# A change to a kernel

A Trainium2 kernel in raw Bass for eight cores. Each change is traced through the code before it is run; then its result is given, and at the end why.

## The inputs

From the reference program:

~~~python
kernel_name = 'mk_seq_preln_d1_jaxref_2048_523892'
def setup_inputs(seed: int = 0):
    np.random.seed(seed)
    _w = jnp.asarray
    def _L0_attn_setup():
        import jax, jax.numpy as jnp
        import numpy as np
        DIM = 2048
        N_HEAD = 16
        HEAD_DIM = DIM // N_HEAD
        key = jax.random.key(seed)
        k1, k2, k3 = jax.random.split(key, 3)
        B, N = (8, 4096)
        x = jax.random.normal(k1, (B, N, DIM), dtype=jnp.float32)
        w_qkv = jax.random.normal(k2, (3 * DIM, DIM), dtype=jnp.float32) * DIM ** (-0.5)
        w_proj = jax.random.normal(k3, (DIM, DIM), dtype=jnp.float32) * DIM ** (-0.5)
        return {'x': x, 'w_qkv': w_qkv, 'w_proj': w_proj}
    _L0_attn_in = _L0_attn_setup()
    def _L0_ffn_setup():
        import jax, jax.numpy as jnp
        import numpy as np
        LHS_BITS = 8
        RHS_BITS = 8
        def fake_quant(x, bits, axes):
            qmax = 2.0 ** (bits - 1) - 1.0
            amax = jnp.max(jnp.abs(x), axis=axes, keepdims=True)
            scale = jnp.where(amax > 0, amax / qmax, jnp.ones_like(amax))
            q = jnp.clip(jnp.round(x / scale), -qmax, qmax) * scale
            return x + jax.lax.stop_gradient(q - x)
        key = jax.random.key(seed)
        k1, k2, k3 = jax.random.split(key, 3)
        B, S, D, F = (4, 2048, 2048, 2048)
        x = jax.random.normal(k1, (B, S, D), dtype=jnp.float32)
        kernel = jax.random.normal(k2, (D, F), dtype=jnp.float32) * (1.0 / np.sqrt(D))
        bias = jax.random.normal(k3, (F,), dtype=jnp.float32) * 0.02
        return {'x': x, 'kernel': kernel, 'bias': bias}
    _L0_ffn_in = _L0_ffn_setup()
    _d = {
        "L0_attn_x": _L0_attn_in["x"],
        "L0_attn_w_qkv": _L0_attn_in["w_qkv"],
        "L0_attn_w_proj": _L0_attn_in["w_proj"],
        "L0_ffn_kernel": _L0_ffn_in["kernel"],
        "L0_ffn_bias": _L0_ffn_in["bias"],
    }
    _x0 = _d["L0_attn_x"]
    _d["L0_attn_x"] = jax.random.normal(jax.random.fold_in(jax.random.key(seed), 1), (1, 8192, 2048), dtype=_x0.dtype)
    del _x0
    return _d
~~~

## The kernel

This version passes the check below. Parts that the changes do not touch are left out, as marked.

~~~python
import numpy as np
import ml_dtypes
import concourse.bass as bass
import concourse.mybir as mybir
from concourse.bass_utils import run_bass_kernel_spmd
BF = ml_dtypes.bfloat16
F32 = mybir.dt.float32
BF16 = mybir.dt.bfloat16
I16 = mybir.dt.int16
AF = mybir.ActivationFunctionType
ALU = mybir.AluOpType
AX = mybir.AxisListType
NL, D, H, HD, E = 1024, 2048, 16, 128, 6144
NT, NC, NE, NG = 8, 16, 48, 32
SCALE = float(HD) ** -0.5
EPS = 1e-5
GUARD = 1e-30
Q = 1.0 / 127.0
MAGIC = 12582912.0
NW = 6
HEADE = 4
TAILE = NW
PREP0, PREPN = 8, 4
VT = 6
JOBS = ([(e, 0) for e in range(HEADE)] + [(e, 1) for e in range(HEADE)]
        + [(e, h) for e in range(HEADE, NE - TAILE) for h in range(2)]
        + [(e, 0) for e in range(NE - TAILE, NE)]
        + [(e, 1) for e in range(NE - TAILE, NE)])
NJ = len(JOBS)
JIDX = {jb: j for j, jb in enumerate(JOBS)}
NQ = NJ - TAILE
P0 = TAILE
Y0 = P0 + 32
NS = Y0 + 32
YORD = ([(k, u) for u in range(4) for k in range(2)]
        + [(k, u) for k in range(2, NT) for u in range(4)])
YIDX = {ku: y for y, ku in enumerate(YORD)}
L0, LP = P0 + 5, 6
LASTF = ((0, 2), (2, 3), (3, 4))
LASTC = ((1536, 1792), (1792, 2048), (0, 512), (512, 1024), (1024, 1536))
WP_WITH = {20: (0, 0), 23: (0, 1), 26: (1, 0), 29: (1, 1), 41: (0, 2), 42: (0, 3),
           43: (1, 2), 44: (1, 3), 45: (2, 0), 46: (2, 1), 47: (2, 2)}
SLOTB = (0, 1, 5)
def _qbank(j):
    if j == 10:
        return 5
    if j >= NQ:
        return SLOTB[(j - NQ) % 3]
    return j % 5 if j < NQ - 10 else j % 3
QBANK = [_qbank(j) for j in range(NJ)]
QPREV = [max([i for i in range(j) if QBANK[i] == QBANK[j]], default=None)
         for j in range(NJ)]
def build_program():
    nc = bass.Bass("TRN2", target_bir_lowering=False)
    d_xatt = nc.dram_tensor("x_att", [NL, D], F32, kind="ExternalInput").ap()
    d_xres = nc.dram_tensor("x_res", [NL, D], F32, kind="ExternalInput").ap()
    d_wqkv = nc.dram_tensor("wqkv", [128 * NE, D], F32, kind="ExternalInput").ap()
    d_wp = nc.dram_tensor("wp", [512, 8192], F32, kind="ExternalInput").ap()
    d_wk = nc.dram_tensor("wk", [D, D], F32, kind="ExternalInput").ap()
    d_bias = nc.dram_tensor("bias", [1, D], F32, kind="ExternalInput").ap()
    d_ident = nc.dram_tensor("ident", [128, 128], BF16, kind="ExternalInput").ap()
    d_neg = nc.dram_tensor("neg", [128, 128], BF16, kind="ExternalInput").ap()
    d_out = nc.dram_tensor("out", [NL, D], F32, kind="ExternalOutput").ap()
    d_kq = nc.dram_tensor("kq_spill", [512, 8192], BF16).ap()
    d_bq = nc.dram_tensor("bq_spill", [1, D], F32).ap()
    BASE = 16640
    def A(name, shape, dt, offset):
        return nc.alloc_sbuf_tensor_at(name, shape, dt, offset=BASE + offset)
    aT = A("aT", [128, 16384], BF16, offset=0)
    qT = A("qT", [128, 16384], BF16, offset=32768)
    kT = A("kT", [128, 16384], BF16, offset=65536)
    vT = A("vT", [128, 16384], BF16, offset=98304)
    wpq = [A(f"wpq{u}", [128, 8192], BF16,
             offset=131072 + 16384 * u) for u in range(4)]
    wqb = [A(f"wqb{i}", [128, 2048], BF16, offset=180224 + 4096 * i)
           for i in range(NW)]
    Ebuf = [A(f"Ebuf{i}", [128, 512], BF16, offset=204800 + 1024 * i)
            for i in range(2)]
# ... lines 79 to 83 left out
    xbuf = [A(f"xbuf{t}", [128, 2048], F32,
              offset=(131072 + 8192 * t) if t < 6 else (65536 + 8192 * (t - 6)))
            for t in range(NT)]
    abuf = [A(f"abuf{i}", [128, 2048], BF16, offset=81920 + 4096 * i)
# ... lines 88 to 105 left out
    kq = [A(f"kq{u}", [128, 8192], BF16,
            offset=16384 if u == 0 else 131072 + 16384 * (u - 1))
          for u in range(4)]
    V8 = [A(f"V8{i}", [128, 2048], BF16, offset=4096 * i) for i in range(2)]
# ... lines 110 to 112 left out
    tt = [A(f"tt{i}", [128, 2048], F32,
            offset=180224 + 8192 * i if i < 2 else 200704) for i in range(3)]
    def cc(i, n=1):
        return cols[:, i:i + n]
    C_BN = [0, 24]
    C_BN2 = [48, 72]
    C_MV = [96 + 2 * t for t in range(8)]
    C_RS = [112 + t for t in range(8)]
    C_NB = [120 + t for t in range(8)]
    C_KA, C_KS, C_KR = 128, 129, 130
    C_NM = [164, 168]
    C_DEN = [180, 184]
    C_RD = [188, 192]
    C_MV2 = [196 + 2 * t for t in range(8)]
    C_NMU = [212 + t for t in range(8)]
    C_RS2 = [220 + t for t in range(8)]
    C_AM = [228 + t for t in range(8)]
    C_SC = [287 + t for t in range(8)]
    C_RR = [244 + t for t in range(8)]
    C_SX = [252 + t for t in range(8)]
    C_YM = [260, 262]
    C_SY = [268 + t for t in range(8)]
    C_RY = [276 + t for t in range(8)]
    C_EPS = 284
    C_NHALF = 285
    pF = [nc.alloc_psum_tensor(f"pF{i}", [128, 512], F32) for i in range(6)]
    pH = [nc.alloc_psum_tensor(f"pH{i}", [128, 1024], BF16) for i in range(2)]
    sems, cnt = {}, {}
    def S_(name):
        if name not in sems:
            sems[name] = nc.semaphore(name).__enter__()
            cnt[name] = 0
        return sems[name]
    def inc(instr, name, k=1):
        h = S_(name)
        instr.then_inc(h, k)
        cnt[name] += k
        return (name, cnt[name])
    def wt(eng, handle):
        eng.wait_ge(S_(handle[0]), handle[1])
    def xr_half(b, h):
        c0 = 8192 * h + 1024 * b
        return xr[:, c0:c0 + 1024]
    def xr_quarter(b, u):
        c0 = 8192 * (u // 2) + 1024 * b + 512 * (u % 2)
        return xr[:, c0:c0 + 512]
    def xr_cols(b, c0, c1):
        o = 8192 * (c0 // 1024) + 1024 * b + c0 % 1024
        return xr[:, o:o + c1 - c0]
    def xr_tile(b):
        return xr.rearrange("p (h b c) -> p b h c", h=2, b=8)[:, b, :, :]
    def y_int(k):
        return yI[:, 2048 * k:2048 * (k + 1)]
    def halves(tile):
        return tile.rearrange("p (h c) -> p h c", h=2)
    def qkv_dst(e, h):
        T = (qT, kT, vT)[e // 16]
        return T.rearrange("p (x i t) -> p i x t", x=512, i=16, t=2)[
            :, e % 16, 256 * h:256 * h + 256, :]
    def qkv_src(j):
        return pF[QBANK[j]][:, :].rearrange("p (x t) -> p x t", x=256, t=2)
    def at_dst(t, hb):
        n0 = 128 * (t % 4)
        return aT.rearrange("p (h c n) -> p h c n", h=2, c=NC)[
            :, t // 4, 8 * hb:8 * hb + 8, n0:n0 + 128]
    def piece_dst(t, i):
        n0 = 128 * (t % 4) + 32 * i
        return aT.rearrange("p (h c n) -> p h c n", h=2, c=NC)[:, 1, :, n0:n0 + 32]
    def piece_cols(t):
        c0 = 96 + 32 * (t - VT)
        m2 = hst[:, c0:c0 + 8].rearrange("p (i k) -> p i k", i=4)
        return c0, m2, hst[:, c0 + 8:c0 + 12], hst[:, c0 + 12:c0 + 16]
    def wait_job_evac(eng, j):
        if j % 2 == 0:
            eng.wait_ge(S_("qEvV"), j // 2 + 1)
        else:
            eng.wait_ge(S_("qEvS"), j // 2 + 1)
    with nc.Block() as blk:
        @blk.sync
        def _(sync):
# ... lines 193 to 219 left out
            def v_transpose(b):
                if b == 0:
                    sync.wait_ge(S_("qEvV"), NQ // 2)
                    sync.wait_ge(S_("qEvS"), NQ // 2)
                elif b == 4:
                    sync.wait_ge(S_("qEvV"), NJ // 2)
                    sync.wait_ge(S_("qEvS"), NJ // 2)
                if b >= 2:
                    sync.wait_ge(S_("tO"), 4 * b - 4)
                inc(sync.dma_start_transpose(
                    V8[b % 2].rearrange("p (c n) -> p c n", c=NC),
                    vT[:, 2048 * b:2048 * (b + 1)]), f"vT{b}", 16)
            def l_transpose(b):
                sync.wait_ge(S_("lQ"), 2 * b + 2)
                inc(sync.dma_start_transpose(
                    xqT[:, 2048 * b:2048 * (b + 1)].rearrange(
                        "p (c n) -> p c n", c=NC), qx[:, :]), f"lT{b}", 16)
            def kq_load(u):
                if u == 0:
                    sync.wait_ge(S_("kSp0"), 128)
                    sync.wait_ge(S_("kSp1"), 128)
                    sync.wait_ge(S_("qMM"), NJ)
                else:
                    sync.wait_ge(S_("pMM"), 28 + u)
                inc(sync.dma_start(kq[u][:, :], d_kq[128 * u:128 * (u + 1), :]),
                    f"kqL{u}", 16)
            def out_store(k):
                sync.wait_ge(S_("yR"), k + 1)
                if k == NT - 2:
                    sync.wait_ge(S_("yRg"), 1)
                inc(sync.dma_start(
                    d_out[128 * k:128 * (k + 1), :].rearrange(
                        "p (h c) -> p h c", h=2), xr_tile(k)), "oS", 16)
# ... lines 253 to 256 left out
            v_transpose(5)
            v_transpose(6)
            l_transpose(1)
            v_transpose(7)
            l_transpose(2)
            sync.wait_ge(S_("tO"), NG)
            sync.wait_ge(S_("bSt"), 16)
            inc(sync.dma_start(bqb[:, :], d_bq.partition_broadcast(128)),
                "bqL", 16)
            kq_load(1)
            l_transpose(3)
            kq_load(2)
            kq_load(3)
            l_transpose(4)
            out_store(0)
            l_transpose(5)
            out_store(1)
            l_transpose(6)
            out_store(2)
            out_store(3)
            l_transpose(7)
            for k in range(4, NT - 1):
                out_store(k)
            k = NT - 1
            for i, (c0, c1) in enumerate(LASTC):
                sync.wait_ge(S_("yRq"), i + 1)
                inc(sync.dma_start(
                    d_out[128 * k:128 * (k + 1), c0:c1],
                    xr_cols(k, c0, c1)), "oS", 16)
            sync.wait_ge(S_("oS"), 16 * (NT + 4))
        @blk.gpsimd
        def _(g):
            def wq_load(e):
                inc(g.dma_start(wqb[e % NW][:, :],
                                d_wqkv[128 * e:128 * (e + 1), :]),
                    f"wL{e % NW}", 16)
            def wp_load(u, i):
                inc(g.dma_start(wpq[u][:, 2048 * i:2048 * (i + 1)],
                                d_wp[128 * u:128 * (u + 1),
                                     2048 * i:2048 * (i + 1)]),
                    f"wpL{u}", 16)
            def rstd(t):
                g.wait_ge(S_("aVar"), t + 1)
                h = inc(g.tensor_tensor(cc(C_RS[t]), cc(C_MV[t] + 1), cc(C_NHALF),
                                        ALU.pow), "aRs")
                if t < 4:
                    wt(g, h)
                    g.wait_ge(S_("aMu"), t + 1)
                    inc(g.tensor_tensor(cc(C_NB[t]), cc(C_NB[t]), cc(C_RS[t]),
                                        ALU.mult), "aRs")
            def rstd4(t):
                g.wait_ge(S_("aVar"), t + 1)
                _, m2, rs, nb = piece_cols(t)
                h = inc(g.tensor_tensor(rs, m2[:, :, 1],
                                        cc(C_NHALF).broadcast_to([128, 4]),
                                        ALU.pow), "aRs4")
                wt(g, h)
                inc(g.tensor_tensor(nb, m2[:, :, 0], rs, ALU.mult), "aRs4")
            g.wait_ge(S_("vNh"), 1)
            rstd(0)
            for e in range(NE):
                if e < 5:
                    g.wait_ge(S_(f"xL{e + 1}"), 16)
                if e >= NW:
                    g.wait_ge(S_("qMM"), JIDX[(e - NW, 1)] + 1)
                wq_load(e)
                if e < 5:
                    rstd(e + 1)
                if e == 5:
                    rstd4(6)
                    rstd4(7)
                if e == 41:
                    g.wait_ge(S_("kSp0"), 128)
                    g.wait_ge(S_("kSp1"), 128)
                if e in WP_WITH:
                    wp_load(*WP_WITH[e])
            def norm(n):
                g.wait_ge(S_("vRc"), n + 1)
                e3 = Ebuf[n % 2].rearrange("p (j n) -> p j n", j=4)
                rb = cc(C_RD[n % 2], 4).unsqueeze(2).broadcast_to([128, 4, 128])
                inc(g.tensor_tensor(e3, e3, rb, ALU.mult), "gNm")
            wp_load(2, 3)
            for n in range(NG):
                norm(n)
                if n < 4:
                    g.wait_ge(S_("qMM"), JIDX[(NE - TAILE + n, 1)] + 1)
                    wp_load(3, n)
            k = NT - 2
            g.wait_ge(S_("yZ"), k + 1)
            h1 = xr_half(k, 1)
            h = inc(g.tensor_scalar(tt[k % 3][:, 1024:2048], y_int(k)[:, 1024:2048],
                                    cc(C_SY[k]), None, ALU.mult), "gS")
            wt(g, h)
            inc(g.tensor_tensor(h1, h1, tt[k % 3][:, 1024:2048], ALU.add), "yRg")
        @blk.scalar
        def _(s):
            def norm(t):
                s.wait_ge(S_("aRs"), 2 * t + 2)
                inc(s.activation(abuf[t % 4][:, :], xbuf[t][:, :], AF.Identity,
                                 bias=cc(C_NB[t]), scale=cc(C_RS[t])), "aN")
            def norm4(t):
                s.wait_ge(S_("aRs4"), 2 * (t - VT) + 2)
                s.wait_ge(S_("aT"), 2 * (t - 3))
                _, _, rs, nb = piece_cols(t)
                for i in range(4):
                    cs = slice(512 * i, 512 * (i + 1))
                    inc(s.activation(abuf[t % 4][:, cs], xbuf[t][:, cs], AF.Identity,
                                     bias=nb[:, i:i + 1], scale=rs[:, i:i + 1]), "aN4")
            def at_evac(t):
                s.wait_ge(S_("aT"), 2 * t + 2)
                src = pH[1][:, :].rearrange("p (c n) -> p c n", c=8)
                inc(s.copy(at_dst(t, 1), src), "aEvS")
            def q_evac(j):
                e, h = JOBS[j]
                s.wait_ge(S_("qMM"), j + 1)
                if e == 16:
                    s.wait_ge(S_("bSt"), 16)
                if e < 16:
                    inc(s.activation(qkv_dst(e, h), qkv_src(j), AF.Copy,
                                     scale=SCALE), "qEvS" if j % 2 else "qEvV")
                else:
                    inc(s.copy(qkv_dst(e, h), qkv_src(j)), "qEvS")
            def k_round(ft):
                s.wait_ge(S_("kSc"), ft + 1)
                if ft >= 1:
                    s.wait_ge(S_("kQ"), ft)
                inc(s.activation(wkz.rearrange("p (c n) -> p c n", c=NC),
                                 wkf[ft % 2].rearrange("p (n c) -> p c n", c=NC),
                                 AF.Copy, bias=MAGIC), "kZ")
            def exps(g):
                s.wait_ge(S_("vMx"), g + 1)
                if g >= 2:
                    s.wait_ge(S_("vTr"), g - 1)
                for j in range(4):
                    cs = slice(128 * j, 128 * (j + 1))
                    i = s.activation(Ebuf[g % 2][:, cs], pF[3 + g % 2][:, cs],
                                     AF.Exp, bias=cc(C_NM[g % 2] + j),
                                     accum_out=cc(C_DEN[g % 2] + j))
                inc(i, "sEx")
            def mask(g):
                if g == 0:
                    s.wait_ge(S_("cN"), 16)
                    s.wait_ge(S_("qEvV"), (NQ - 10) // 2)
                if g >= 2:
                    s.wait_ge(S_("sEx"), g - 1)
                inc(s.copy(pF[3 + g % 2].rearrange("p (j n) -> p j n", j=4),
                           neg[:, :].unsqueeze(1).broadcast_to([128, 4, 128])), "sMk")
            def xres_load(b):
                s.wait_ge(S_("tS"), 4 * b + 4)
                s.wait_ge(S_(f"vT{b}"), 16)
                inc(s.dma_start(
                    xr_tile(b), d_xres[128 * b:128 * (b + 1), :].rearrange(
                        "p (h c) -> p h c", h=2)), f"xrL{b}", 16)
            def st_evac(g):
                s.wait_ge(S_("tO"), g + 1)
                inc(s.copy(sT[:, 512 * g:512 * (g + 1)], pF[2][:, :]), "sSt")
            def l_center(b, h):
                cs = slice(1024 * h, 1024 * (h + 1))
                if h == 0:
                    s.wait_ge(S_("lMu"), b + 1)
                    if b >= 1:
                        s.wait_ge(S_("lQ"), 2 * b)
                inc(s.activation(zb[:, cs], xr_half(b, h), AF.Identity,
                                 bias=cc(C_NMU[b])), "lC")
            def l_rstd(b):
                h = inc(s.activation(cc(C_RS2[b]), cc(C_MV2[b] + 1), AF.Ln,
                                     bias=cc(C_EPS)), "sS")
                wt(s, h)
                inc(s.activation(cc(C_RS2[b]), cc(C_RS2[b]), AF.Exp,
                                 scale=-0.5), "lRs")
            def l_round(b, h):
                cs = slice(1024 * h, 1024 * (h + 1))
                if h == 0:
                    s.wait_ge(S_("lR"), b + 1)
                inc(s.activation(zb[:, cs], zb[:, cs], AF.Copy,
                                 bias=MAGIC, scale=cc(C_RR[b])), "lZ")
            def y_round(k):
                s.wait_ge(S_("yS"), k + 1)
                inc(s.activation(y_int(k), tt[k % 3][:, :], AF.Relu,
                                 scale=cc(C_RY[k])), "yZ")
            s.wait_ge(S_("aVar0"), 1)
            inc(s.activation(cc(C_EPS + 2), cc(C_EPS), AF.Ln), "sS")
            norm(0)
            norm(1)
            at_evac(0)
            norm(2)
            at_evac(1)
            norm(3)
            at_evac(3)
            at_evac(4)
            q_evac(1)
            at_evac(5)
            q_evac(2)
            norm4(6)
            q_evac(3)
            norm4(7)
            for j in range(4, NQ):
                if j % 2 == 1:
                    q_evac(j)
                ft, ph = (j - PREP0) // PREPN, (j - PREP0) % PREPN
                if ph == 3 and 0 <= ft < NC:
                    k_round(ft)
                if j in (NQ - 5, NQ - 3):
                    mask((j - NQ + 5) // 2)
            for sl in range(NS + 2):
                if 1 <= sl <= TAILE and (NQ + sl - 1) % 2 == 1:
                    q_evac(NQ + sl - 1)
                b, r = (sl - L0) // LP, (sl - L0) % LP
                if 0 <= b < NT:
                    if r < 2:
                        l_center(b, r)
                    if 3 <= r < 5:
                        l_round(b, r - 3)
                if sl < NG:
                    exps(sl)
                if 2 <= sl < NG + 2:
                    st_evac(sl - 2)
                if sl < NG and sl % 4 == 3:
                    xres_load(sl // 4)
                if sl + 2 < NG:
                    mask(sl + 2)
                if 0 <= b < NT and r == 0:
                    l_rstd(b)
                r = sl - Y0 - 5
                if r in (3, 4):
                    y_round(r - 3)
                if r >= 8 and r % 4 == 0 and r // 4 < NT - 1:
                    y_round(r // 4)
            k = NT - 1
            s.wait_ge(S_("yS"), NT)
            for c0, c1 in LASTC[1:]:
                cs = slice(c0, c1)
                inc(s.activation(y_int(k)[:, cs], tt[k % 3][:, cs], AF.Relu,
                                 scale=cc(C_RY[k])), "yQ")
        @blk.vector
        def _(v):
            def stats(t):
                v.wait_ge(S_(f"xL{t}"), 16)
                c0 = C_BN[t % 2]
                for q4 in range(4):
                    h = inc(v.bn_stats(cc(c0 + 6 * q4, 6),
                                       xbuf[t][:, 512 * q4:512 * (q4 + 1)]),
                            "vS")
                wt(v, h)
                h = inc(v.bn_aggr(cc(C_MV[t], 2), cc(c0, 24)), "vS")
                wt(v, h)
                inc(v.tensor_scalar(cc(C_MV[t] + 1), cc(C_MV[t] + 1), EPS, None,
                                    ALU.add), "aVar")
                if t < 4:
                    inc(v.tensor_scalar(cc(C_NB[t]), cc(C_MV[t]), -1.0, None,
                                        ALU.mult), "aMu")
            def norm(t):
                v.wait_ge(S_("aRs"), t + 5)
                v.wait_ge(S_("aT"), 2 * (t - 3))
                inc(v.tensor_scalar(abuf[t % 4][:, :], xbuf[t][:, :], cc(C_MV[t]),
                                    cc(C_RS[t]), ALU.subtract, ALU.mult), "aN")
            def stats4(t):
                v.wait_ge(S_(f"xL{t}"), 16)
                c0 = C_BN[t % 2]
                for i in range(4):
                    h = inc(v.bn_stats(cc(c0 + 6 * i, 6),
                                       xbuf[t][:, 512 * i:512 * (i + 1)]),
                            "vS")
                wt(v, h)
                bn = hst[0:32, 0:96].rearrange("p (i q k) -> p i q k", i=4, q=4)
                for q in range(4):
                    h = inc(v.tensor_copy(
                        bn[:, :, q, :],
                        cols[32 * q:32 * q + 32, c0:c0 + 24].rearrange(
                            "p (i k) -> p i k", i=4)), "vS")
                wt(v, h)
                m0, m2, _, _ = piece_cols(t)
                for i in range(4):
                    h = inc(v.bn_aggr(hst[0:32, m0 + 2 * i:m0 + 2 * i + 2],
                                      hst[0:32, 24 * i:24 * (i + 1)]), "vS")
                wt(v, h)
                h0 = inc(v.tensor_scalar(m2[0:32, :, 0], m2[0:32, :, 0], -1.0, None,
                                         ALU.mult), "vS")
                h1 = inc(v.tensor_scalar(m2[0:32, :, 1], m2[0:32, :, 1], EPS, None,
                                         ALU.add), "vS")
                wt(v, h0)
                wt(v, h1)
                for q in range(1, 4):
                    i = v.tensor_copy(hst[32 * q:32 * q + 32, m0:m0 + 8],
                                      hst[0:32, m0:m0 + 8])
                inc(i, "aVar")
            def x_transp(t):
                for i in range(4):
                    v.wait_ge(S_("aN4"), 4 * (t - VT) + i + 1)
                    inc(v.transpose(piece_dst(t, i),
                                    abuf[t % 4][:, 512 * i:512 * (i + 1)]), "aTd")
            def at_evac(t, both=False):
                v.wait_ge(S_("aT"), 2 * t + 1)
                src = pH[0][:, :].rearrange("p (c n) -> p c n", c=8)
                inc(v.tensor_copy(at_dst(t, 0), src), "aEvV")
                if both:
                    v.wait_ge(S_("aT"), 2 * t + 2)
                    src = pH[1][:, :].rearrange("p (c n) -> p c n", c=8)
                    inc(v.tensor_copy(at_dst(t, 1), src), "aEvS")
            def q_evac(j):
                e, h = JOBS[j]
                v.wait_ge(S_("qMM"), j + 1)
                if e == 16:
                    v.wait_ge(S_("bSt"), 16)
                if e < 16:
                    inc(v.tensor_scalar(qkv_dst(e, h), qkv_src(j), SCALE, None,
                                        ALU.mult), "qEvV")
                else:
                    inc(v.tensor_copy(qkv_dst(e, h), qkv_src(j)), "qEvV")
            def scale_of(amax, sc, rc, name):
                h = inc(v.tensor_scalar(sc, amax, Q, GUARD, ALU.mult, ALU.max),
                        "vS")
                wt(v, h)
                return inc(v.reciprocal(rc, sc), name)
            def bias_quant():
                v.wait_ge(S_("bL"), 16)
                h = inc(v.reduce_max(cc(C_KA), bia[:, :], AX.X,
                                     apply_absolute_value=True), "vS")
                wt(v, h)
                h = scale_of(cc(C_KA), cc(C_KS), cc(C_KR), "vS")
# ... lines 577 to 583 left out
            def k_scale(ft):
                v.wait_ge(S_(f"kL{ft % 2}"), 16 * (ft // 2 + 1))
                w3 = wkf[ft % 2].rearrange("p (n c) -> p n c", c=NC)
                h = inc(v.reduce_max(kM[:, :], w3, AX.X,
                                     apply_absolute_value=True), "vS")
                wt(v, h)
                h = inc(v.transpose(kMT[:, :], kM[:, :]), "vS")
# ... lines 591 to 619 left out
            def k_mult(ft, h):
                wt(v, h)
                w3 = wkf[ft % 2].rearrange("p (n c) -> p n c", c=NC)
                rb = kRow[ft % 2][:, 128:256].unsqueeze(2).broadcast_to([128, 128, NC])
                inc(v.tensor_tensor(w3, w3, rb, ALU.mult), "kSc")
            def k_quant(ft):
                v.wait_ge(S_("kZ"), ft + 1)
                if ft >= 2:
                    v.wait_ge(S_(f"kSp{ft % 2}"), 16 * (ft // 2))
                inc(v.scalar_tensor_tensor(
                    kqr[ft % 2].rearrange("p (c n) -> p c n", c=NC),
                    wkz.rearrange("p (c n) -> p c n", c=NC), MAGIC,
                    kRow[ft % 2][:, 0:128].unsqueeze(1).broadcast_to([128, NC, 128]),
                    ALU.subtract, ALU.mult), "kQ")
            def row_max(g):
                v.wait_ge(S_("tS"), g + 1)
                inc(v.tensor_reduce(
                    cc(C_NM[g % 2], 4),
                    pF[3 + g % 2].rearrange("p (j n) -> p j n", j=4), AX.X,
                    ALU.max, negate=True), "vMx")
            def a_recip(g):
                v.wait_ge(S_("sEx"), g + 1)
                if g >= 2:
                    v.wait_ge(S_("gNm"), g - 1)
                inc(v.reciprocal(cc(C_RD[g % 2], 4), cc(C_DEN[g % 2], 4)),
                    "vRc")
            def a_transp(g):
                v.wait_ge(S_("gNm"), g + 1)
                if g >= 2:
                    v.wait_ge(S_("tO"), g - 1)
                inc(v.transpose(aTT[g % 2][:, :], Ebuf[g % 2][:, :]), "vTr")
            def p_evac(b, u):
                v.wait_ge(S_("pMM"), 4 * b + u + 1)
                if u == 0:
                    v.wait_ge(S_(f"xrL{b}"), 16)
                xq4 = xr_quarter(b, u)
                h = inc(v.tensor_tensor(xq4, pF[SLOTB[(P0 + 4 * b + u) % 3]][:, :], xq4,
                                        ALU.add), "pEv")
                wt(v, h)
                return inc(v.bn_stats(cc(C_BN2[b % 2] + 6 * u, 6), xq4), "vS")
            def l_mean(b, h):
                wt(v, h)
                h = inc(v.bn_aggr(cc(C_MV2[b], 2), cc(C_BN2[b % 2], 24)), "vS")
                wt(v, h)
                inc(v.tensor_scalar(cc(C_NMU[b]), cc(C_MV2[b]), -1.0, None,
                                    ALU.mult), "lMu")
            def l_max(b, h):
                cs = slice(1024 * h, 1024 * (h + 1))
                v.wait_ge(S_("lC"), 2 * b + h + 1)
                return inc(v.reduce_max(cc(C_AM[b] + 8 * h), zb[:, cs], AX.X,
                                        apply_absolute_value=True), "vS")
            def l_scale(b, h0, h1):
                wt(v, h0)
                wt(v, h1)
                h = inc(v.tensor_tensor(cc(C_AM[b]), cc(C_AM[b]),
                                        cc(C_AM[b] + 8), ALU.max), "vS")
                wt(v, h)
                scale_of(cc(C_AM[b]), cc(C_SC[b]), cc(C_RR[b]), "lR")
                v.wait_ge(S_("lRs"), b + 1)
                inc(v.tensor_tensor(cc(C_SX[b]), cc(C_SC[b]), cc(C_RS2[b]),
                                    ALU.mult), "lSx")
            def l_quant(b, h):
                cs = slice(1024 * h, 1024 * (h + 1))
                v.wait_ge(S_("lZ"), 2 * b + h + 1)
                if b >= 1 and h == 0:
                    v.wait_ge(S_(f"lT{b - 1}"), 16)
                inc(v.tensor_scalar(qx[:, cs], zb[:, cs], MAGIC, None,
                                    ALU.subtract), "lQ")
            def y_evac(k, u):
                y = YIDX[(k, u)]
                v.wait_ge(S_("yMM"), y + 1)
                if u == 0:
                    v.wait_ge(S_("lSx"), k + 1)
                if k == 0 and u == 0:
                    v.wait_ge(S_("bqL"), 16)
                cs = slice(512 * u, 512 * (u + 1))
                return inc(v.scalar_tensor_tensor(
                    tt[k % 3][:, cs], pF[y % 4][:, :], cc(C_SX[k]),
                    bqb[:, cs], ALU.mult, ALU.add), "yEv")
            def y_scale(k, h):
                wt(v, h)
                h = inc(v.reduce_max(cc(C_YM[k % 2]), tt[k % 3][:, :], AX.X),
                        "vS")
                wt(v, h)
                scale_of(cc(C_YM[k % 2]), cc(C_SY[k]), cc(C_RY[k]), "yS")
            def y_add_half(k):
                v.wait_ge(S_("yZ"), k + 1)
                h0 = xr_half(k, 0)
                inc(v.scalar_tensor_tensor(h0, y_int(k)[:, 0:1024], cc(C_SY[k]), h0,
                                           ALU.mult, ALU.add), "yR")
            def y_add(k):
                v.wait_ge(S_("yZ"), k + 1)
                inc(v.scalar_tensor_tensor(xr_tile(k), halves(y_int(k)),
                                           cc(C_SY[k]), xr_tile(k), ALU.mult,
                                           ALU.add), "yR")
            inc(v.memset(cc(C_EPS), EPS), "aVar0")
            inc(v.memset(cc(C_NHALF), -0.5), "vNh")
            inc(v.memset(aTT[0][:, :], 0.0), "vZ")
            stats(0)
            stats(1)
            at_evac(0)
            stats(2)
            at_evac(1)
            stats(3)
            at_evac(2, both=True)
            stats(4)
            at_evac(3)
            norm(4)
            q_evac(0)
            stats(5)
            at_evac(4)
            norm(5)
            at_evac(5)
            stats4(6)
            stats4(7)
            x_transp(6)
            x_transp(7)
            v.wait_ge(S_("qEvV"), 2)
            for j in range(4, NQ):
                if j % 2 == 0:
                    q_evac(j)
                ft, ph = (j - PREP0) // PREPN, (j - PREP0) % PREPN
                if ph == 0 and 0 <= ft < NC:
                    h_ks = k_scale(ft)
                if ph == 1 and 1 <= ft <= NC:
                    k_quant(ft - 1)
                if ph == 2 and 0 <= ft < NC:
                    k_mult(ft, h_ks)
                if j == PREP0 + 1:
                    bias_quant()
            for sl in range(NS + 1):
                if sl < NG:
                    row_max(sl)
                if 1 <= sl <= NG:
                    a_transp(sl - 1)
                f = sl - 1
                if 0 <= f < TAILE and (NQ + f) % 2 == 0:
                    q_evac(NQ + f)
                if P0 <= f < Y0:
                    b, u = (f - P0) // 4, (f - P0) % 4
                    h_bn = p_evac(b, u)
                    if u == 3:
                        l_mean(b, h_bn)
                if Y0 <= f < NS - 1:
                    k, u = YORD[f - Y0]
                    h_ev = y_evac(k, u)
                    if u == 3 and k < NT - 1:
                        y_scale(k, h_ev)
                    if k == NT - 1 and u >= 1:
                        if u == 1:
                            wt(v, h_ev)
# ... lines 771 to 789 left out
                if r in (3, 4):
                    y_add(r - 3)
                if r >= 8 and r % 4 == 0 and r // 4 < NT - 2:
                    y_add(r // 4)
                if sl == NS - 2:
# ... lines 795 to 806 left out
                h_ev = inc(v.scalar_tensor_tensor(
                    tt[k % 3][:, cs], pF[3 + h2][:, 0:128 * (f1 - f0)], cc(C_SX[k]),
                    bqb[:, cs], ALU.mult, ALU.add), "yEv")
                wt(v, h_ev)
                h_y2 = inc(v.reduce_max(cc(C_YM[k % 2] + 3 + h2),
                                        tt[k % 3][:, cs], AX.X), "vS")
            wt(v, h_y4)
            wt(v, h_y2)
            h = inc(v.tensor_scalar(cc(C_SY[k]), cc(C_YM[k % 2] + 5), Q,
                                    cc(C_YM[k % 2]), ALU.mult, ALU.max), "vS")
            wt(v, h)
            wt(v, inc(v.reciprocal(cc(C_RY[k]), cc(C_SY[k])), "yS"))
            for i, (c0, c1) in enumerate(LASTC):
                if i == 0:
                    h = inc(v.tensor_scalar(y_int(k)[:, c0:c1], tt[k % 3][:, c0:c1],
                                            cc(C_RY[k]), 0.0, ALU.mult, ALU.max),
                            "vS")
                    wt(v, h)
                else:
                    v.wait_ge(S_("yQ"), i)
                xp = xr_cols(k, c0, c1)
                inc(v.scalar_tensor_tensor(xp, y_int(k)[:, c0:c1], cc(C_SY[k]), xp,
                                           ALU.mult, ALU.add), "yRq")
        @blk.tensor
        def _(tn):
            def a_transpose(t):
                tn.wait_ge(S_("aN"), t + 1)
                for hb in range(2):
                    if t >= 1:
                        tn.wait_ge(S_("aEvV" if hb == 0 else "aEvS"), t)
                    for j in range(8):
                        c = 8 * hb + j
                        tr = tn.transpose(pH[hb][:, 128 * j:128 * (j + 1)],
                                          abuf[t % 4][:, 128 * c:128 * (c + 1)],
                                          ident[:, :])
                    inc(tr, "aT")
            def q_part(j, c0, c1):
                e, h = JOBS[j]
                if c0 == 0:
                    if h == 0:
                        tn.wait_ge(S_(f"wL{e % NW}"), 16 * (e // NW + 1))
                    if QPREV[j] is not None:
                        wait_job_evac(tn, QPREV[j])
                for c in range(c0, c1):
                    mm = tn.matmul(pF[QBANK[j]][:, :],
                                   wqb[e % NW][:, 128 * c:128 * (c + 1)],
                                   aT[:, 8192 * h + 512 * c:
                                      8192 * h + 512 * (c + 1)],
                                   start=(c == 0), stop=(c == NC - 1))
                if c1 == NC:
                    inc(mm, "qMM")
            def q_tiles(j, t0, t1, a=0, b=NC):
                e, h = JOBS[j]
                tn.wait_ge(S_(f"wL{e % NW}"), 16)
                if t0 == 0 and QPREV[j] is not None:
                    wait_job_evac(tn, QPREV[j])
                if 4 * h + t1 <= VT:
                    tn.wait_ge(S_("aEvV"), 4 * h + t1)
                    tn.wait_ge(S_("aEvS"), 4 * h + t1)
                else:
                    tn.wait_ge(S_("aTd"), 4 * (4 * h + t1 - VT))
                for c in range(a, b):
                    c0 = 8192 * h + 512 * c
                    mm = tn.matmul(pF[QBANK[j]][:, 128 * t0:128 * t1],
                                   wqb[e % NW][:, 128 * c:128 * (c + 1)],
                                   aT[:, c0 + 128 * t0:c0 + 128 * t1],
                                   start=(c == 0), stop=(c == NC - 1))
                if t1 == 4 and b == NC:
                    inc(mm, "qMM")
            def scores(g):
                if g == 0:
                    tn.wait_ge(S_("qEvV"), NQ // 2)
                    tn.wait_ge(S_("qEvS"), NQ // 2)
                if g == 16:
                    tn.wait_ge(S_("qEvV"), NJ // 2)
                    tn.wait_ge(S_("qEvS"), NJ // 2)
                tn.wait_ge(S_("sMk"), g + 1)
                for j in range(4):
                    out = pF[3 + g % 2][:, 128 * j:128 * (j + 1)]
                    c0 = 512 * g + 128 * j
                    mm = tn.matmul(out, qT[:, c0:c0 + 128], kT[:, c0:c0 + 128],
                                   start=False, stop=True, skip_group_check=True)
                inc(mm, "tS")
            def av(g):
                tn.wait_ge(S_("vTr"), g + 1)
                if g % 4 == 0:
                    tn.wait_ge(S_(f"vT{g // 4}"), 16)
                if g >= 1:
                    tn.wait_ge(S_("sSt"), g)
                for j in range(4):
                    cs = slice(128 * j, 128 * (j + 1))
                    c0 = 512 * (g % 4) + 128 * j
                    mm = tn.matmul(pF[2][:, cs],
                                   V8[(g // 4) % 2][:, c0:c0 + 128],
                                   aTT[g % 2][:, cs], start=True, stop=True)
                inc(mm, "tO")
            def p_part(b, u, c0, c1):
                f = P0 + 4 * b + u
                if c0 == 0:
# ... lines 906 to 909 left out
                    if f - 3 < P0:
                        wait_job_evac(tn, NQ + f - 3)
                    else:
                        tn.wait_ge(S_("pEv"), f - 3 - P0 + 1)
                for m in range(c0, c1):
                    if u == 0 and m == 12:
                        tn.wait_ge(S_("sSt"), 4 * b + 4)
                    mm = tn.matmul(pF[SLOTB[f % 3]][:, :],
# ... lines 918 to 920 left out
                                   start=(m == 0), stop=(m == NC - 1))
                if c1 == NC:
                    inc(mm, "pMM")
            def y_part(k, u, c0, c1):
                y = YIDX[(k, u)]
                if c0 == 0:
# ... lines 927 to 937 left out
                        tn.wait_ge(S_("yEv"), y - 3)
                w = kq[u].rearrange("p (f c n) -> p c f n", f=4, c=NC, n=128)
                for c in range(c0, c1):
                    mm = tn.matmul(pF[y % 4][:, :],
                                   xqT[:, 2048 * k + 128 * c:
                                       2048 * k + 128 * (c + 1)],
                                   w[:, c, :, :],
                                   start=(c == 0), stop=(c == NC - 1))
                if c1 == NC:
                    inc(mm, "yMM")
            def y_last():
                k, u = NT - 1, 3
                w = kq[u].rearrange("p (f c n) -> p c f n", f=4, c=NC, n=128)
                for h, (f0, f1) in enumerate(LASTF):
                    if h == 0:
                        tn.wait_ge(S_("yEv"), 4 * NT - 4)
                    elif h == 1:
                        tn.wait_ge(S_("sEx"), NG)
                    else:
                        tn.wait_ge(S_("pEv"), 32)
                    for c in range(NC):
                        mm = tn.matmul(pF[3 + h][:, 0:128 * (f1 - f0)],
                                       xqT[:, 2048 * k + 128 * c:
                                           2048 * k + 128 * (c + 1)],
                                       w[:, c, f0:f1, :],
                                       start=(c == 0), stop=(c == NC - 1))
                    inc(mm, "yMM")
            def warm(n):
                for i in range(n):
                    tn.matmul(pF[5][:, :], aTT[0][:, 0:128], aTT[0][:, :],
                              start=True, stop=True)
            tn.wait_ge(S_("vZ"), 1)
            warm(43)
            tn.wait_ge(S_("cL"), 16)
            for t in range(3):
                a_transpose(t)
                warm(9 if t < 2 else 7)
            q_tiles(0, 0, 3, 0, 12)
            a_transpose(3)
            q_tiles(0, 0, 3, 12, NC)
            q_tiles(0, 3, 4)
            q_part(1, 0, 8)
            a_transpose(4)
            q_part(1, 8, NC)
            q_tiles(4, 0, 1)
            q_tiles(5, 0, 1)
            q_part(2, 0, 8)
            a_transpose(5)
            q_part(2, 8, NC)
            q_tiles(6, 0, 2)
            q_tiles(4, 1, 2)
            q_tiles(5, 1, 2)
            q_part(3, 0, NC)
            q_tiles(7, 0, 2)
            q_part(8, 0, 14)
            for j in range(4, 8):
                q_tiles(j, 2, 3)
            q_part(10, 0, 14)
            for j in range(4, 8):
                q_tiles(j, 3, 4)
            q_part(8, 14, NC)
            q_part(9, 0, NC)
            q_part(10, 14, NC)
            for j in range(11, NQ):
                q_part(j, 0, NC)
            for sl in range(NS):
                if 1 <= sl < NG:
                    scores(sl)
                for half in range(2):
                    c0, c1 = 8 * half, 8 * half + 8
                    if sl == 0 and half == 1:
                        scores(0)
                    if sl < P0:
                        q_part(NQ + sl, c0, c1)
                    elif sl < Y0:
                        p_part((sl - P0) // 4, (sl - P0) % 4, c0, c1)
                    elif sl < NS - 1:
                        y_part(*YORD[sl - Y0], c0, c1)
                    elif half == 0:
                        y_last()
                    if half == 1 and 2 <= sl <= NG + 1:
                        av(sl - 2)
    return nc
_CACHE = {}
def _host_inputs(L0_attn_x, L0_attn_w_qkv, L0_attn_w_proj, L0_ffn_kernel,
                 L0_ffn_bias):
    x = np.ascontiguousarray(np.asarray(L0_attn_x, dtype=np.float32)[0])
    Wqkv = np.asarray(L0_attn_w_qkv, dtype=np.float32)
    Wqkv = np.ascontiguousarray(
# ... lines 1027 to 1063 left out
def kernel(L0_attn_x, L0_attn_w_qkv, L0_attn_w_proj, L0_ffn_kernel, L0_ffn_bias):
    in_maps, rows_all = _host_inputs(L0_attn_x, L0_attn_w_qkv, L0_attn_w_proj,
                                     L0_ffn_kernel, L0_ffn_bias)
    if "p" not in _CACHE:
        _CACHE["p"] = build_program()
    res = run_bass_kernel_spmd(_CACHE["p"], in_maps, core_ids=list(range(8)))
    out = np.empty((1, 8192, 2048), dtype=np.float32)
    for k in range(8):
        out[0, rows_all[k]] = res.results[k]["out"]
    return out
~~~

## The check

Each version is built for the chip and then run in the instruction-level simulator with its race detector on. The run must end, and the outputs must be finite and agree with the reference within bounds. A version can fail by a data race, a semaphore race, a deadlock, NaN or inf, wrong values, a read of memory that it has not written, or a refusal by the build. The simulator fills memory that was never written with NaN and refuses most reads of bytes that still belong to an earlier tile.

## Change 1, to the kernel above

~~~diff
--- before.py
+++ after.py
@@ -290,6 +290,11 @@
                 inc(g.dma_start(wqb[e % NW][:, :],
                                 d_wqkv[128 * e:128 * (e + 1), :]),
                     f"wL{e % NW}", 16)
+            def wq_half(e, i):
+                inc(g.dma_start(wqb[e][:, 1024 * i:1024 * (i + 1)],
+                                d_wqkv[128 * e:128 * (e + 1),
+                                       1024 * i:1024 * (i + 1)]),
+                    f"wL{e}" if i else f"wH{e}", 16)
             def wp_load(u, i):
                 inc(g.dma_start(wpq[u][:, 2048 * i:2048 * (i + 1)],
                                 d_wp[128 * u:128 * (u + 1),
@@ -319,7 +324,11 @@
                     g.wait_ge(S_(f"xL{e + 1}"), 16)
                 if e >= NW:
                     g.wait_ge(S_("qMM"), JIDX[(e - NW, 1)] + 1)
-                wq_load(e)
+                if e < HEADE:
+                    wq_half(e, 0)
+                    wq_half(e, 1)
+                else:
+                    wq_load(e)
                 if e < 5:
                     rstd(e + 1)
                 if e == 5:
@@ -362,7 +371,11 @@
                     cs = slice(512 * i, 512 * (i + 1))
                     inc(s.activation(abuf[t % 4][:, cs], xbuf[t][:, cs], AF.Identity,
                                      bias=nb[:, i:i + 1], scale=rs[:, i:i + 1]), "aN4")
-            def at_evac(t):
+            def at_evac(t, both=False):
+                if both:
+                    s.wait_ge(S_("aT"), 2 * t + 1)
+                    src = pH[0][:, :].rearrange("p (c n) -> p c n", c=8)
+                    inc(s.copy(at_dst(t, 0), src), "aEvV")
                 s.wait_ge(S_("aT"), 2 * t + 2)
                 src = pH[1][:, :].rearrange("p (c n) -> p c n", c=8)
                 inc(s.copy(at_dst(t, 1), src), "aEvS")
@@ -442,7 +455,7 @@
             norm(2)
             at_evac(1)
             norm(3)
-            at_evac(3)
+            at_evac(3, both=True)
             at_evac(4)
             q_evac(1)
             at_evac(5)
@@ -723,11 +736,10 @@
             stats(3)
             at_evac(2, both=True)
             stats(4)
-            at_evac(3)
             norm(4)
             q_evac(0)
+            at_evac(4)
             stats(5)
-            at_evac(4)
             norm(5)
             at_evac(5)
             stats4(6)
@@ -840,11 +852,16 @@
                                           abuf[t % 4][:, 128 * c:128 * (c + 1)],
                                           ident[:, :])
                     inc(tr, "aT")
+            def wait_weights(e, c0, c1):
+                if e < HEADE and c0 < 8:
+                    tn.wait_ge(S_(f"wH{e}"), 16)
+                if e >= HEADE or c1 > 8:
+                    tn.wait_ge(S_(f"wL{e % NW}"), 16 * (e // NW + 1))
             def q_part(j, c0, c1):
                 e, h = JOBS[j]
+                if h == 0 and (c0 == 0 or e < HEADE):
+                    wait_weights(e, c0, c1)
                 if c0 == 0:
-                    if h == 0:
-                        tn.wait_ge(S_(f"wL{e % NW}"), 16 * (e // NW + 1))
                     if QPREV[j] is not None:
                         wait_job_evac(tn, QPREV[j])
                 for c in range(c0, c1):
@@ -857,7 +874,7 @@
                     inc(mm, "qMM")
             def q_tiles(j, t0, t1, a=0, b=NC):
                 e, h = JOBS[j]
-                tn.wait_ge(S_(f"wL{e % NW}"), 16)
+                wait_weights(e, a, b)
                 if t0 == 0 and QPREV[j] is not None:
                     wait_job_evac(tn, QPREV[j])
                 if 4 * h + t1 <= VT:
@@ -971,23 +988,25 @@
             tn.wait_ge(S_("cL"), 16)
             for t in range(3):
                 a_transpose(t)
-                warm(9 if t < 2 else 7)
-            q_tiles(0, 0, 3, 0, 12)
+                warm(9 if t < 2 else 3)
+            q_tiles(0, 0, 3, 0, 8)
             a_transpose(3)
-            q_tiles(0, 0, 3, 12, NC)
+            q_tiles(0, 0, 3, 8, NC)
             q_tiles(0, 3, 4)
             q_part(1, 0, 8)
             a_transpose(4)
             q_part(1, 8, NC)
             q_tiles(4, 0, 1)
+            q_part(2, 0, 8)
             q_tiles(5, 0, 1)
-            q_part(2, 0, 8)
             a_transpose(5)
             q_part(2, 8, NC)
-            q_tiles(6, 0, 2)
+            q_tiles(6, 0, 1)
+            q_part(3, 0, 8)
             q_tiles(4, 1, 2)
             q_tiles(5, 1, 2)
-            q_part(3, 0, NC)
+            q_tiles(6, 1, 2)
+            q_part(3, 8, NC)
             q_tiles(7, 0, 2)
             q_part(8, 0, 14)
             for j in range(4, 8):
~~~

### Trace

1. Hunks, in order.
   - gpsimd: new `wq_half(e, i)` writes 1024 columns of `wqb[e]`, on `wH{e}` for i=0 and `wL{e}` for i=1.
   - gpsimd loop: e<4 issues two halves instead of `wq_load`.
   - scalar `at_evac` gains `both`, which copies `pH[0]` and increments `aEvV`.
   - scalar program: `at_evac(3, both=True)`.
   - vector program: `at_evac(3)` removed; `at_evac(4)` moved between `q_evac(0)` and `stats(5)`.
   - tensor: `wait_weights`, used by `q_part` and `q_tiles`.
   - tensor program: `warm(3)` at t=2, job 0 split at c=8, parts of jobs 2, 3 and 6 reordered or split.

2. Weight halves. Are all bytes covered before use? `wq_half(e, 0)` fills columns 0..1023 (c 0..7) and `wq_half(e, 1)` fills 1024..2047 (c 8..15). `q_tiles(0, 0, 3, 0, 8)` gives c0=0, c1=8: it waits only `wH0`>=16 and reads c 0..7. `q_tiles(0, 0, 3, 8, NC)` waits `wL0`>=16. `q_part(1, 0, 8)` waits `wH1`, and `q_part(1, 8, NC)` passes `h == 0 and (c0 == 0 or e < HEADE)` and waits `wL1`. Jobs 4..7 are h=1 and go through `q_tiles` with a=0, b=16, so both waits are met. Each semaphore carries one DMA of 16 here, so the Trainium skill's DMA page, which says two in-flight DMAs sharing one semaphore can fill each other's count, raises nothing.

3. Later counts on `wL`. For e=0..3 only half 1 increments `wL{e}`, giving 16; `wq_load(e+6)` takes it to 32, and `16 * (e // NW + 1)` = 32 for e=6..9. For e=4, `q_part(8, 0, 14)` waits `wL4`>=16; `q_part(8, 14, NC)` skips it after the earlier wait on the same queue. The overwrite of `wqb[0]` at e=6 waits `qMM` >= JIDX[(0,1)]+1 = 5. Counts agree.

4. Scalar `at_evac(3, both=True)` on `aEvV`. This semaphore now has two incrementing engines: vector for t=0,1,2, scalar for t=3, vector for 4 and 5. Can the increments swap? Scalar waits `aT`>=7, which follows `a_transpose(3)` hb=0, which waits `aEvV`>=3, the vector's third. Vector `at_evac(4)` waits `aT`>=9, reached after `a_transpose(4)` hb=0, which waits `aEvV`>=4, the scalar's. The chain orders 3 before 4 before 5. `aEvS` has vector at t=2 and scalar at t=3, chained by `a_transpose(3)` hb=1 waiting `aEvS`>=3. The operands are ones scalar may touch: a PSUM read and an SBUF write.

5. PSUM banks for the reorder. Banks are j%5: jobs 0 and 5 on bank 0, 1 and 6 on bank 1, 2 and 7 on bank 2, 3 alone so far on bank 3, 4 on bank 4. `q_tiles(5, 0, 1)` waits QPREV 0 through `qEvV`>=1; `q_tiles(6, 0, 1)` waits job 1 through `qEvS`>=1, produced by scalar `q_evac(1)`, which sits before `at_evac(5)`. Job 6 tile 0 finishes c=15 before tile 1 starts, in other columns, so a second start clears no open sum. The transposes write `pH`, other tensors. `qMM` still completes 0, 1, 2, 3 before 4..7.

6. Tile waits. `q_tiles(6, 0, 1)`: h=1, 4+1=5, so both `aEvV` and `aEvS` >= 5, met by `at_evac(4)`. `q_tiles(6, 1, 2)` needs 6, met after `a_transpose(5)`. Vector reaches `at_evac(4)` after `q_evac(0)`, which needs `qMM`>=1 from `q_tiles(0, 3, 4)`; that needs counts of 4, the last from scalar. Scalar reaches it after `norm(3)`. No cycle appears.

7. Removed vector `at_evac(3)`: the wait that leaves with it is `aT`>=7. Who relied on it? The next vector instruction with a shared semaphore is `norm(4)`, which increments `aN`. Scalar increments `aN` for t=0..3: `norm(0)`, `norm(1)`, `norm(2)`, `norm(3)`. Tensor waits `tn.wait_ge(S_("aN"), t + 1)`, so `a_transpose(3)` waits `aN`>=4 and means `norm(3)`.

8. Before the change, `norm(4)` came after `aT`>=7, and `aT` reaches 7 only after `a_transpose(3)` has passed `aN`>=4 with four scalar increments. Now what holds `norm(4)`? Its own lines: `v.wait_ge(S_("aRs"), t + 5)` = 9, and `v.wait_ge(S_("aT"), 2 * (t - 3))` = 2. Earlier on the vector queue, `at_evac(2, both=True)` waits `aT`>=6, which implies `aN`>=3, hence `norm(2)` only.

9. Does `aRs`>=9 imply `norm(3)`? `aRs` counts two per tile for t=0..3 (8), then one for `rstd(4)`. `rstd(4)` runs at e=3 and waits `xL4` and `aVar`>=5; `aVar` comes from vector `stats(4)`. The gpsimd path never waits on `aN` or anything scalar produces there. So the ninth increment follows `rstd(3)`, which is `norm(3)`'s input, and not `norm(3)` itself.

10. Could scalar be held behind? Scalar runs `norm(2)`, `at_evac(1)` (waits `aT`>=4), then `norm(3)` (waits `aRs`>=8) over 2048 columns. Vector after `at_evac(2)` runs `stats(4)` if `xL4` is in, then `norm(4)`. Nothing printed orders the two. With `norm(4)` first, `aN` goes 3 to 4 by the vector, `a_transpose(3)` passes, and it reads `abuf[3]`, which `norm(3)` may still be writing. The wait `aN`>=4 can be met by either engine's increment.

11. Other shared counters after the removal. `qEvV`: vector `q_evac(0)`, then scalar `q_evac(2)`; scalar first passes `at_evac(5)`, `aT`>=12, so `a_transpose(5)` passed `aN`>=6, which needs vector `norm(5)`, queued after `q_evac(0)`. That remains ordered. `abuf[0]` for `norm(4)` is free by `aT`>=2.

12. Partly left-out lines (_host_inputs, bias_quant, k_scale, p_part, y_part) play no part in this. The one fault found is the `aN` count: two engines' increments unordered against the wait for 4, which a race detector meets by ordering alone, whatever the timing. The unordered read of `abuf[3]` is its consequence and ranks second; stale values rank behind that. The forecast is a semaphore race on `aN`.

Verdict before the run: it fails with a semaphore race (chance of passing: 6 in 100).

### Result

The version failed with a semaphore race.

~~~text
SemaphoreRace: DVE (I-1169) increments semaphore 175:aN from 4 to 5 and is not ordered after PE (I-2677)'s wait for it >= 4, which can be met by Activation (I-498) (incremented it to 4) and also by this update: on hardware the wait may pass after either.
~~~

## Trying a fix

Steps 7 to 10 found this fault: PE's wait for aN >= 4 is in a_transpose(3), Activation's update to 4 is norm(3), and DVE's is norm(4). Waiting for aN >= t in the vector norm orders DVE after the counted increments and leaves the moved copy on Activation.

~~~diff
--- before.py
+++ after.py
@@ -521,4 +521,5 @@
             def norm(t):
                 v.wait_ge(S_("aRs"), t + 5)
+                v.wait_ge(S_("aN"), t)
                 v.wait_ge(S_("aT"), 2 * (t - 3))
                 inc(v.tensor_scalar(abuf[t % 4][:, :], xbuf[t][:, :], cc(C_MV[t]),
~~~

For t=4 only the four scalar norms can raise aN to 4, so the DVE increment follows every increment that PE's wait counts. For t=5 the count of 5 is DVE's own earlier one. Scalar norm(3) needs only aRs >= 8 and aT >= 4, both reachable before vector norm(4), so no cycle is added. The recounted aEvV, aEvS and qEvV orders hold. The remaining risk is a hidden fault in the reordered start. Chance of passing: 90 in 100.

The patched version passed the check.

The run confirms that the added wait removes the reported race and that no other fault shows, though the patched version was not run on a chip. The patch cures the fault. It gives up any start of the vector's `norm(4)` before the scalar's `norm(3)` is done. For t=5 the wait adds nothing, since the vector's `at_evac(4)` before it waits for `aT` >= 9, which follows the wait for `aN` >= 5 in `a_transpose(4)`. A wait for `aT` >= 7 before `norm(4)` was another place to mend.

## Why change 1 failed

For a wait for at least a count, an increment that the wait did not count is safe if it is ordered after the wait, or after the increments that the wait counted. Before the change the vector's wait in `at_evac(3)` gave the first of these orders; the added line gives the second.

A chip can be harmed: the Trainium skill's architecture page says engines run in parallel and synchronise only through semaphores. If `norm(4)` comes first, `a_transpose(3)` may read `abuf[3]` before `norm(3)` has written it (not run).

The trace in hindsight. Steps 7 to 10 decided it, and they hold. Step 10 walks the schedule in which the vector makes the fourth increment; in the reported run the scalar made it and the vector the fifth, with the same order missing. The patched version's pass settles, for the simulator, the doubts of steps 2 to 6 and 11 over weight halves, bank order and the mixed `aEvV` and `qEvV`. The unordered read of `abuf[3]`, named in step 12 as the consequence, goes with the race, since the added wait orders it. No deciding step rested on left-out lines.

To carry over. When an instruction with a wait is moved off an engine, list what that wait ordered for later increments on the same queue, above all those on a counter that two engines increment and a third waits for by total.
